# A change to a kernel

A Trainium2 kernel in Tile. Each change is traced through the code before it is run; then its result is given, and at the end why.

## The inputs

From the reference program:

~~~python
kernel_name = 'mk_seq_postln_d1_jaxref_r4_1a40e1'
_drawn_inputs = setup_inputs
def setup_inputs(seed: int=0):
    np.random.seed(seed)
    _w = jnp.asarray
    def _L0_attn_setup():
        import jax, jax.numpy as jnp
        import numpy as np
        import math
        B, N, E, D = (4, 2048, 256, 64)
        key = jax.random.key(seed)
        kx, kq, kk, kv, ko = jax.random.split(key, 5)
        x = jax.random.normal(kx, (B, N, E), dtype=jnp.float32)
        wq = jnp.sign(jax.random.normal(kq, (D, E), dtype=jnp.float32)) / math.sqrt(E)
        wk = jnp.sign(jax.random.normal(kk, (D, E), dtype=jnp.float32)) / math.sqrt(E)
        wv = jnp.sign(jax.random.normal(kv, (D, E), dtype=jnp.float32)) / math.sqrt(E)
        wo = jnp.sign(jax.random.normal(ko, (E, D), dtype=jnp.float32)) / math.sqrt(D)
        return {'x': x, 'wq': wq, 'wk': wk, 'wv': wv, 'wo': wo}
    _L0_attn_in = _L0_attn_setup()
    def _L0_ffn_setup():
        import jax, jax.numpy as jnp
        import numpy as np
        D_IN, D_HID = (256, 1024)
        def _ternary(key, shape):
            return jax.random.randint(key, shape, -1, 2).astype(jnp.float32)
        def _tlin(x, w, s):
            return jnp.einsum('bsi,oi->bso', x, w) * s
        key = jax.random.key(seed)
        ks = jax.random.split(key, 12)
        inv = lambda fan: 1.0 / np.sqrt(fan).astype(np.float32)
        return {'x': jax.random.normal(ks[0], (4, 512, D_IN), dtype=jnp.float32), 'w1_w': _ternary(ks[1], (D_HID, D_IN)), 'w1_s': jax.random.uniform(ks[2], (D_HID,), dtype=jnp.float32) * inv(D_IN), 'w2_w': _ternary(ks[3], (D_HID, D_IN)), 'w2_s': jax.random.uniform(ks[4], (D_HID,), dtype=jnp.float32) * inv(D_IN), 'h1_w': _ternary(ks[5], (D_HID, D_HID)), 'h1_s': jax.random.uniform(ks[6], (D_HID,), dtype=jnp.float32) * inv(D_HID), 'h2_w': _ternary(ks[7], (D_HID, D_HID)), 'h2_s': jax.random.uniform(ks[8], (D_HID,), dtype=jnp.float32) * inv(D_HID), 'w3_w': _ternary(ks[9], (D_IN, D_HID)), 'w3_s': jax.random.uniform(ks[10], (D_IN,), dtype=jnp.float32) * inv(D_HID)}
    _L0_ffn_in = _L0_ffn_setup()
    _d = {'L0_attn_x': _L0_attn_in['x'], 'L0_attn_wq': _L0_attn_in['wq'], 'L0_attn_wk': _L0_attn_in['wk'], 'L0_attn_wv': _L0_attn_in['wv'], 'L0_attn_wo': _L0_attn_in['wo'], 'L0_ffn_w1_w': _L0_ffn_in['w1_w'], 'L0_ffn_w1_s': _L0_ffn_in['w1_s'], 'L0_ffn_w2_w': _L0_ffn_in['w2_w'], 'L0_ffn_w2_s': _L0_ffn_in['w2_s'], 'L0_ffn_h1_w': _L0_ffn_in['h1_w'], 'L0_ffn_h1_s': _L0_ffn_in['h1_s'], 'L0_ffn_h2_w': _L0_ffn_in['h2_w'], 'L0_ffn_h2_s': _L0_ffn_in['h2_s'], 'L0_ffn_w3_w': _L0_ffn_in['w3_w'], 'L0_ffn_w3_s': _L0_ffn_in['w3_s']}
    _x0 = _d['L0_attn_x']
    _d['L0_attn_x'] = jax.random.normal(jax.random.fold_in(jax.random.key(seed), 1), (1, 4096, 256), dtype=_x0.dtype)
    del _x0
    return _d
def setup_inputs(seed=0):
    import zlib
    import numpy as np
    out = dict(_drawn_inputs(seed))
    spreads = {}
    factors = {'L0_ffn_w1_w': 8.0,
     'L0_ffn_w1_s': 8.0,
     'L0_ffn_w2_w': 8.0,
     'L0_ffn_w2_s': 8.0,
     'L0_ffn_h1_w': 8.0,
     'L0_ffn_h1_s': 8.0,
     'L0_ffn_h2_w': 8.0,
     'L0_ffn_h2_s': 8.0,
     'L0_ffn_w3_w': 8.0,
     'L0_ffn_w3_s': 8.0}
    for name, (base, spread) in spreads.items():
        noise = np.random.default_rng([zlib.crc32(name.encode()), seed]).standard_normal(out[name].shape)
        drawn = base * np.exp(spread * noise) if base else spread * noise
        out[name] = jnp.asarray(drawn.astype(out[name].dtype))
    for name, factor in factors.items():
        out[name] = (out[name] * factor).astype(out[name].dtype)
    return out
~~~

## The kernel

This version passes the check below. Parts that the changes do not touch are left out, as marked.

~~~python
import functools
import math
from collections import deque
from contextlib import ExitStack
import concourse.bass as bass
import concourse.tile as tile
from concourse import mybir
from concourse.masks import make_identity
from concourse._compat import with_exitstack
F32 = mybir.dt.float32
FR = mybir.dt.float32r
BF = mybir.dt.bfloat16
I32 = mybir.dt.int32
AF = mybir.ActivationFunctionType
ALU = mybir.AluOpType
AX = mybir.AxisListType
PSUM = bass.MemoryType.PSUM
DRAM = bass.MemoryType.DRAM
P = 128
B = 32
NTOK = 4096
E = 256
D = 64
H = 1024
T = 512
NT = NTOK // T
NP = NT // 2
NS = T // P
KE = E // P
KH = H // P
HK = KH // 2
EPS = 1e-5
WARM = 7
CSCALE = math.sqrt(3.0 / D)
SPREAD = 2.0**5
S1, S2, S3, S4, A11, A12, A22 = range(7)
AGAIN = [getattr(mybir.EngineType, e) for e in ("Activation", "PE", "DVE", "SP")]
@with_exitstack
def block_kernel(ctx: ExitStack, tc: tile.TileContext, a: dict, out: bass.AP):
    nc = tc.nc
    cp = ctx.enter_context(tc.tile_pool(name="const", bufs=1))
    def const(name, shape, dt=F32):
        return cp.tile(shape, dt, tag=name, name=name)
    s1 = const("s1", [P, KH])
    s2 = const("s2", [P, KH])
    hs1 = const("hs1", [P, KH])
    hs2 = const("hs2", [P, KH])
    s3 = const("s3", [P, E])
    ident = const("ident", [P, P])
    mhalf = const("mhalf", [P, NS])
    once = const("once", [P, 1])
    ones = const("ones", [P, 1])
    row = const("row", [1, P])
    eps = const("eps", [P, 1])
    inexact = const("inexact", [P, 1])
    m2hi = const("m2hi", [P, E], FR)
    m2lo = const("m2lo", [P, E], FR)
    flag = const("flag", [1, 1], I32)
    def rstd_of(pool, mv, tag, n=NS):
        r = pool.tile([P, NS], F32, tag=f"r{tag}", name=f"r{tag}")
        nc.vector.tensor_scalar(r[:, :n], mv[:, :n, 1], EPS, None, ALU.add)
        nc.gpsimd.tensor_tensor(r[:, :n], r[:, :n], mhalf[:, :n], ALU.pow)
        return r
    fast = ExitStack()
    fast.enter_context(tc.manual_schedule())
    dp = fast.enter_context(tc.tile_pool(name="dram", bufs=1, space=DRAM))
    bp = fast.enter_context(tc.tile_pool(name="banks", bufs=1, space=PSUM))
    wp = fast.enter_context(tc.tile_pool(name="weights", bufs=1))
    p1 = fast.enter_context(tc.tile_pool(name="one", bufs=1))
    p2 = fast.enter_context(tc.tile_pool(name="two", bufs=2))
    p3 = fast.enter_context(tc.tile_pool(name="three", bufs=3))
    bank = [bp.tile([P, T], F32, tag=f"bank{i}", name=f"bank{i}") for i in range(8)]
# ... lines 73 to 75 left out
    aux = [bank[6], bank[7]]
    def weight(name, shape):
        return wp.tile(shape, FR, tag=name, name=name)
    w1 = weight("w1", [P, KE, H])
    w2 = weight("w2", [P, KE, H])
    w3 = weight("w3", [P, KH, E])
    wq = weight("wq", [P, KE, P])
    stacks = weight("stk", [P, NT, T])
    stk = [stacks[:, t, :] for t in range(NT)]
    fb = [wp.tile([P, HK, T], F32, tag=f"f{i}", name=f"f{i}") for i in range(6)]
    ops = [(weight(f"hi{i}", [P, HK, T]), weight(f"lo{i}", [P, HK, T])) for i in range(3)]
    xT = wp.tile([P, 2, KE, T], F32, tag="xT", name="xT")
    sw = [
        dp.tile([7, 2, P, HK, T // 2], F32, tag=f"sw{i}", name=f"sw{i}") for i in range(2)
    ]
    x2 = {}
    def load_x(t, then=lambda d: None):
        x = p2.tile([P, NS, E], F32, tag="x", name=f"x{t}")
        for g in range(NS // 2):
            c = slice(2 * g, 2 * g + 2)
            then(nc.sync.dma_start(out=x[:, c, :], in_=a["x"][t][:, c, :]))
        return x
    def attention_out(t):
        ps = []
        for g in range(NS // 2):
            po = aux[g].rearrange("p (j e) -> p j e", j=2)
            for j in range(2):
                q = stk[t][:, (2 * g + j) * P : (2 * g + j + 1) * P]
                nc.tensor.matmul(po[:, j, :], q, m2hi, start=True, stop=False)
                nc.tensor.matmul(po[:, j, :], q, m2lo, start=False, stop=True)
            ps.append(po)
        return ps
    def norm_stats(us, mv, s0):
        st = p2.tile([P, 2, 6], F32, tag="bn", name="bn")
        for j, u in enumerate(us):
            nc.vector.bn_stats(st[:, j, :], u)
        for j in range(len(us)):
            nc.vector.bn_aggr(mv[:, s0 + j, :], st[:, j, :])
    def attend_norm(t, x, ps, pool):
        mv = p2.tile([P, NS, 2], F32, tag="mv1", name=f"mv1_{t}")
        y = pool.tile([P, NS, E], F32, tag=f"x2_{t // 2 % 2}", name=f"x2_{t}", bufs=2)
        r = {}
        x2[t] = y
        def add(g, j=slice(0, 2)):
            u = x[:, 2 * g : 2 * g + 2, :][:, j, :]
            nc.vector.tensor_tensor(u, u, ps[g][:, j, :], ALU.add)
        def stats(g):
            norm_stats([x[:, 2 * g + j, :] for j in range(2)], mv, 2 * g)
        def root(g):
            r[g] = rstd_of(p2, mv[:, 2 * g : 2 * g + 2, :], "a", 2)
        def norm(s, engine=nc.vector):
            engine.tensor_scalar(
                y[:, s, :], x[:, s, :], mv[:, s, 0:1],
                r[s // 2][:, s % 2 : s % 2 + 1], ALU.subtract, ALU.mult,
            )
        def norm_on_act(minus):
            for s in range(NS):
                nc.scalar.activation(
                    y[:, s, :], x[:, s, :], AF.Identity, bias=minus[:, s : s + 1], scale=1.0
                )
                nc.scalar.activation(
                    y[:, s, :], y[:, s, :], AF.Identity, scale=r[s // 2][:, s % 2 : s % 2 + 1]
                )
        def minus_mean():
            m = p2.tile([P, NS], F32, tag="mm", name=f"mm{t}")
            nc.vector.tensor_scalar(m, mv[:, :, 0], -1.0, None, ALU.mult)
            return m
        norm.on_act = norm_on_act, minus_mean
        return add, stats, root, norm
    def turn_on_pe(t, slot):
        hi, lo = slot
        j = t % 2
        def turn(s0, s1):
            for k in range(KE):
                for s in range(s0, s1):
                    nc.tensor.transpose(
                        aux[k][:, s * P : (s + 1) * P], x2[t][:, s, k * P : (k + 1) * P], ident
                    )
        def split(s0, s1):
            c = slice(s0 * P, s1 * P)
            for k in range(KE):
                h = hi[:, 2 * j + k, c]
                nc.scalar.copy(h, aux[k][:, c])
                nc.vector.tensor_tensor(
                    lo[:, 2 * j + k, c], aux[k][:, c], h.bitcast(F32), ALU.subtract
                )
# ... lines 162 to 176 left out
    def move(n):
        for _ in range(min(n, len(moves))):
            moves.popleft()()
    taken = [1]
    def next_slot():
        s = ops[taken[0] % 3]
        taken[0] += 1
        return s
    def convert(src):
        hi, lo = next_slot()
        for h in range(2):
            c = slice(2 * h, 2 * h + 2)
            nc.scalar.copy(hi[:, c, :], src[:, c, :])
            nc.vector.tensor_tensor(
                lo[:, c, :], src[:, c, :], hi[:, c, :].bitcast(F32), ALU.subtract
            )
        return hi, lo
    MOVES = 14
    FILL = {2: 2.0, 3: 4.0, 4: 1.5, 5: 3.5}
    PLACE = {A11: (0, 0), A12: (HK, 0), A22: (HK, T)}
    ORDER = [A11, A12, S2, S1, S3, A22, S4]
    wanted = deque((p, layer, m, h) for p in range(NP) for layer in range(2) for m in ORDER for h in range(2))
    held = deque()
    HELD = 5
    def block(layer, m, h):
        k0, o0 = PLACE[m]
        c = slice(o0 + h * T // 2, o0 + (h + 1) * T // 2)
        return a[f"h{layer + 1}"][:, k0 : k0 + HK, c]
    copies = deque((layer, m, h) for layer in range(2) for m in PLACE for h in range(2))
    products = [0]
    COPY = (1, 2, *range(8, 14), *range(15, 19))
    def copy():
        layer, m, h = copies.popleft()
        nc.sync.dma_start(out=sw[layer][m, h], in_=block(layer, m, h))
    def fetch(most=HELD):
        while wanted and len(held) < most:
            p, layer, m, h = wanted.popleft()
            w = p1.tile([P, HK, T // 2], FR, tag="ws", name=f"ws{m}", bufs=HELD)
            if p == 0 and m in PLACE:
                nc.gpsimd.dma_start(out=w, in_=block(layer, m, h))
            else:
                nc.sync.dma_start(out=w.bitcast(F32), in_=sw[layer][m, h])
            held.append(w)
    def product(ps, part, start):
        for h in range(2):
            w = held.popleft()
# ... lines 223 to 234 left out
        move(MOVES)
    def plus(dst, u, v, op=ALU.add, engine=nc.vector):
        engine.tensor_tensor(dst, u, v, op)
    background = deque()
# ... lines 239 to 258 left out
    def square_layer(xb, first, sc, tail, spare, ahead=None):
        ba, bb, bc, bd, b5, b6 = xb
        def gelu(dst, src, o):
            nc.scalar.activation(dst, src, AF.Gelu, scale=sc[:, o : o + 1])
        def both(h):
            c = slice(2 * h, 2 * h + 2)
            plus(ba[:, c], bb[:, c], ba[:, c], ALU.subtract)
            plus(b5[:, c], bd[:, c], ba[:, c], ALU.subtract)
        def c11(o):
            plus(b6[:, o], b6[:, o], be[o])
            gelu(b6[:, o], b6[:, o], o)
        def c22(o):
            plus(bb[:, o], bb[:, o], be[o])
            gelu(bb[:, o], bb[:, o], HK + o)
        def c12(o):
            plus(ba[:, o], ba[:, o], be[o])
            gelu(ba[:, o], ba[:, o], o)
# ... lines 276 to 280 left out
        for h in range(2):
            c = slice(2 * h, 2 * h + 2)
            plus(bb[:, c], bd[:, c], bb[:, c], ALU.subtract)
        for o in range(HK):
            nc.scalar.copy(b6[:, o], al[o])
        product(be, first[1], True)
        t1 = convert(ba)
        for h in range(2):
            c = slice(2 * h, 2 * h + 2)
            plus(bc[:, c], bc[:, c], b5[:, c], ALU.subtract)
        for o in range(HK):
            c11(o)
        product(al, t2, False)
        t3 = convert(bb)
        fill(spare[2])
        for o in range(HK):
            nc.scalar.copy(ba[:, o], al[o])
        product(be, t1, True)
        t4 = convert(bc)
        fill(spare[3])
        if for_act:
            for_act.popleft()()
        product(al, t3, False)
        x22 = convert(bd)
        fill(spare[4])
        for o in range(HK):
            nc.scalar.copy(bb[:, o], al[o])
        if for_act:
            for_act.popleft()()
        for o in range(HK):
            c22(o)
        product(al, t4, False)
        n1 = convert(b6)
        fill(spare[5])
        for o in range(HK):
            gelu(b5[:, o], al[o], HK + o)
        product(be, x22, False)
        n2 = convert(b5)
        if ahead:
            ahead(bb)
        for o in range(3):
            c12(o)
        return (b6, ba, b5, bb, bc, bd), (n1, n2), functools.partial(c12, 3)
    att = ExitStack()
    q1 = att.enter_context(tc.tile_pool(name="att1", bufs=1))
    q2 = att.enter_context(tc.tile_pool(name="att2", bufs=2))
    wkv = q1.tile([P, KE, P], F32, tag="wkv", name="wkv")
    wo = q1.tile([D, E], F32, tag="wo", name="wo")
    es = q1.tile([D, 2, D], F32, tag="es", name="es")
    V = 3 * D
    wvkq = q1.tile([P, KE, V], FR, tag="wvkq", name="wvkq")
    wq1 = q1.tile([P, KE, D], F32, tag="wq1", name="wq1")
    nc.sync.dma_start(out=wkv, in_=a["wkv"])
    xt = [fb[t // 2][:, 2 * (t % 2) : 2 * (t % 2) + 2, :] for t in range(NT)]
    last = {}
    for t in range(NT):
        for c in (slice(0, T // 2), slice(T // 2, T)) if t == 0 else (slice(0, T),):
            last[t] = nc.sync.dma_start(out=xt[t][:, :, c], in_=a["xt"][t][:, :, c])
        if t == 1:
            nc.sync.dma_start(out=wq1, in_=a["wq"][:, :, :D])
    make_identity(nc, ident)
    nc.gpsimd.memset(mhalf, -0.5)
    nc.gpsimd.memset(ones, 1.0)
    nc.gpsimd.memset(row, 1.0)
    nc.gpsimd.memset(eps, EPS)
    nc.scalar.activation(once, mhalf[:, :1], AF.Silu)
    nc.scalar.copy(wvkq[:, :, : 2 * D], wkv)
    nc.vector.scalar_tensor_tensor(
        xT[:, 0, :, : 2 * D], wkv, 0.0, wvkq[:, :, : 2 * D].bitcast(F32),
        ALU.add, ALU.not_equal, accum_out=inexact,
    )
    def raw_blocks(layer, k, raw, queue=nc.sync):
        w = a[f"h{layer + 1}"]
        return [
            queue.dma_start(
                out=raw[:, 2 * j : 2 * j + 2, :].rearrange("p b o -> p (b o)"),
                in_=w[:, k + j * HK, :],
            )
            for j in range(2)
        ]
    def sums(layer, k, raw):
        a11, a21, a12, a22 = (raw[:, i, :].bitcast(F32) for i in range(4))
        if layer == 0 and k < 2:
            so = [
                p1.tile([P, HK, T // 2], FR, tag="ws", name=f"so{layer}", bufs=HELD)
                .rearrange("p k o -> p (k o)").rearrange("p (m o) -> p m o", m=2)
                for _ in range(2)
            ]
        else:
            so = [
                p1.tile([P, 2, T], FR, tag="so", name=f"so{layer}", bufs=2) for _ in range(2)
            ]
        v = [s[:, i, :] for s in so for i in range(2)]
        def store(i):
            nc.gpsimd.dma_start(
                out=sw[layer][2 * i : 2 * i + 2, :, :, k, :].rearrange("m h p o -> p m h o"),
                in_=so[i].bitcast(F32).rearrange("p m (h o) -> p m h o", h=2),
            )
        def first():
            plus(v[0], a21, a22)
            plus(v[1], v[0].bitcast(F32), a11, ALU.subtract)
            store(0)
        def second():
            plus(v[2], a11, a21, ALU.subtract)
            plus(v[3], a12, v[1].bitcast(F32), ALU.subtract)
            store(1)
        return first, second
    xTr = xT.rearrange("p j k t -> p (j k) t")
    raws = fb[4], fb[5], xTr, fb[3]
    xs = {}
    _, last["raw0"] = raw_blocks(0, 0, raws[0])
    xs[0] = load_x(0)
    for name, dst in (("s1", s1), ("s2", s2), ("hs1", hs1), ("hs2", hs2)):
        nc.sync.dma_start(out=dst, in_=a[name])
    def after(d, t):
        tc.add_manual_dep(
            d.ins, last[t].ins.name,
            mybir.DependencyInfo(mybir.DependencyClass.Sync, mybir.DependencyReason.DATA),
            reason="after what is needed first",
        )
    after(nc.gpsimd.dma_start(out=wo, in_=a["wo"]), 5)
    for c in (slice(0, H // 2), slice(H // 2, H)):
        d = nc.gpsimd.dma_start(out=w1[:, :, c], in_=a["w1"][:, :, c])
        if not c.start:
            after(d, "raw0")
        last.setdefault("w1", d)
        last["w2"] = nc.gpsimd.dma_start(out=w2[:, :, c], in_=a["w2"][:, :, c])
    xs[1] = load_x(1, lambda d: after(d, "w1"))
    raw_blocks(0, 1, raws[1])
    nc.sync.dma_start(out=s3, in_=a["s3"].partition_broadcast(P))
    after(raw_blocks(0, 2, raws[2])[0], "w2")
    turn_of_acc = [5]
    def acc():
        turn_of_acc[0] += 1
        return bank[(turn_of_acc[0] - 1) % 6]
    pw = acc()
    for _ in range(WARM):
        nc.tensor.matmul(
            pw, nc.const_aps.tensor(1.0, [P, P], BF), nc.const_aps.tensor(1.0, [P, T], BF),
            start=True, stop=True,
        )
    pe = aux[0][:, :D]
    xh, xl, kv, pq = {}, {}, {}, {}
    home = [
        p1.tile([P, 2, T], F32, tag=tag, name=f"kv_{tag}", bufs=bufs)
        for tag, bufs in (("ws", HELD), ("so", 2), ("so", 2))
    ]
    def kv_place(t):
        if t < 2:
            kv[t] = q2.tile([P, NS, P], F32, tag="kv", name=f"kv{t}")
        else:
            kv[t] = home[t // 2 - 1][:, t % 2, :].rearrange("p (s c) -> p s c", s=NS)
    def keys_values(t):
        x = xt[t]
        pk = acc().rearrange("p (s c) -> p s c", s=NS)
        for s in range(NS):
            for k in range(KE):
                nc.tensor.matmul(
                    pk[:, s, :], x[:, k, s * P : (s + 1) * P], wkv[:, k, :],
                    start=(k == 0), stop=(k == KE - 1),
                )
        kv_place(t)
        for i in ((0,), (2,), (3, 4))[t]:
            halves(i)
        nc.scalar.copy(kv[t], pk)
    def with_queries(t):
        kv_place(t)
        q = stk[t].rearrange("p (s i d) -> p s i d", s=NS, i=2)
        for g in range(2):
            ps = acc()[:, : 2 * V].rearrange("p (s c) -> p s c", s=2)
            for j in range(2):
                s = 2 * g + j
                for i, part in enumerate((xh[t], xl[t])):
                    for k in range(KE):
                        nc.tensor.matmul(
                            ps[:, j, :], part[:, k, s * P : (s + 1) * P], wvkq[:, k, :],
                            start=(i == 0 and k == 0), stop=(i == 1 and k == KE - 1),
                        )
            c = slice(2 * g, 2 * g + 2)
            if g == 0:
                nc.scalar.copy(kv[t][:, c, :], ps[:, :, : 2 * D])
            nc.scalar.copy(q[:, c, 0, :], ps[:, :, 2 * D :])
            nc.vector.tensor_tensor(
                q[:, c, 1, :], ps[:, :, 2 * D :], q[:, c, 0, :].bitcast(F32), ALU.subtract
            )
            if g == 1:
                nc.vector.tensor_copy(kv[t][:, c, :], ps[:, :, : 2 * D])
    def turn_queries(t):
        ps = acc()
        for s in range(NS):
            c = slice(s * P, (s + 1) * P)
            nc.tensor.transpose(ps[:, c], stk[t][:, c].bitcast(F32), ident)
        pq[t] = ps
    def put_queries(t):
        nc.scalar.copy(stk[t], pq[t])
    places = [
        tuple(x[:, 2 * j : 2 * j + 2, :] for x in pair) for pair in ops for j in range(2)
    ]
    def halves(t):
        xh[t], xl[t] = places[t if t < 6 else t - 3]
        n = 2 if t in (WHOLE, WHOLE + 1) else 1
        for h in range(n):
            c = slice(h * T // n, (h + 1) * T // n)
            nc.scalar.copy(xh[t][:, :, c], xt[t][:, :, c])
            nc.vector.tensor_tensor(
                xl[t][:, :, c], xt[t][:, :, c], xh[t][:, :, c].bitcast(F32), ALU.subtract
            )
    def energy(t):
        for s in range(NS):
            nc.tensor.matmul(
                pe[:D], kv[t][:, s, :D], kv[t][:, s, D:P],
                start=(t == 0 and s == 0), stop=(t == NT - 1 and s == NS - 1),
            )
    def queries(t, ks=range(KE)):
        if t not in pq:
            pq[t] = acc()
        for k in ks:
            for i, part in enumerate((xh[t], xl[t])):
                nc.tensor.matmul(
                    pq[t], wq[:, k, :], part[:, k, :],
                    start=(k == 0 and i == 0), stop=(k == KE - 1 and i == 1),
                )
    def stack(t):
        nc.scalar.copy(stk[t], pq[t])
        nc.vector.tensor_tensor(
            stk[t][D:P], pq[t][D:P], stk[t][D:P].bitcast(F32), ALU.subtract
        )
    WHOLE = 3
    early = [*sums(0, 0, raws[0]), *sums(0, 1, raws[1])]
    for w in (wvkq[:, :, 2 * D :], wq[:, :, :D], wq[:, :, D:]):
        nc.vector.tensor_copy(w, wq1)
    for t in range(NT):
        if t < WHOLE:
            keys_values(t)
            continue
        if t + 2 < NT:
            halves(t + 2)
        elif t == NT - 1:
            early[0]()
        with_queries(t)
    queries(0)
    stack(0)
    halves(1)
    early[1]()
    for t in range(NT):
        energy(t)
    for j in range(2):
        nc.scalar.mul(es[:, j, :], pe[:D, :], CSCALE)
    turn_queries(3)
    pm = aux[1][:, :E]
    nc.tensor.matmul(pm, es.rearrange("e c d -> e (c d)"), wo, start=True, stop=True)
    nc.scalar.copy(m2hi, pm)
    nc.vector.tensor_tensor(m2lo, pm, m2hi.bitcast(F32), ALU.subtract)
    queries(1)
    put_queries(3)
    po = attention_out(0)
    for t in range(4, NT):
        turn_queries(t)
        put_queries(t)
    queries(2)
    add, stats, root, norm = attend_norm(0, xs[0], po, p2)
    for j in range(2):
        add(0, j)
    stats(0)
    root(0)
    for j in range(2):
        add(1, j)
    norm(0)
    norm(1)
    stats(1)
    root(1)
    slot = next_slot()
    turn, split = turn_on_pe(0, slot)
    turn(0, 2)
    split(0, 2)
    norm(2)
    norm(3)
    stack(1)
    stack(2)
    def gate_products(ps, w, o, slot, j, c=slice(0, T)):
        for k in range(KE):
            for i, part in enumerate(slot):
                nc.tensor.matmul(
                    ps[:, c], w[:, k, o * P : (o + 1) * P], part[:, 2 * j + k, c],
                    start=(k == 0 and i == 0), stop=(k == KE - 1 and i == 1),
                )
    def first_products(two, o, slot, c):
        for i, part in enumerate(slot):
            for k in range(KE):
                for ps, w in two:
                    nc.tensor.matmul(
                        ps[:, c], w[:, k, o * P : (o + 1) * P], part[:, k, c],
                        start=(k == 0 and i == 0), stop=(k == KE - 1 and i == 1),
                    )
    def gate(i, xb):
        j, o = divmod(i, KH)
        pa, pb = ring[i % 3]
        g = xb[2 * (o // HK) + j][:, o % HK]
        nc.scalar.activation(g, pa, AF.Silu, scale=s1[:, o : o + 1])
        nc.vector.scalar_tensor_tensor(g, pb, s2[:, o : o + 1], g, ALU.mult, ALU.mult)
    steps = {}
    xb = (fb[0], fb[1], fb[2], fb[3], fb[4], fb[5])
    for o in range(3):
        first_products([*zip(ring[o], (w1, w2))], o, slot, slice(0, T // 2))
        if o == 1:
            turn(2, 4)
            split(2, 4)
            early[2]()
            early[3]()
    for o in range(3):
        for ps, w in zip(ring[o], (w1, w2)):
            gate_products(ps, w, o, slot, 0, slice(T // 2, T))
    att.close()
    late = fast.enter_context(tc.tile_pool(name="late", bufs=2))
    po = attention_out(1)
    add, stats, root, norm = attend_norm(1, xs[1], po, p2)
    raw_blocks(0, 3, raws[3])
    nc.gpsimd.dma_start(out=w3, in_=a["w3"])
    gate(0, xb)
    gate(1, xb)
    add(0)
    gate(2, xb)
    add(1)
    for g in range(2):
        stats(g)
        root(g)
    turn, split = turn_on_pe(1, slot)
    for i in range(3, 2 * KH):
        for ps, w in zip(ring[i % 3], (w1, w2)):
# ... lines 610 to 617 left out
        if i in (11, 14):
            t = 2 + i // 14
            steps[t] = attend_norm(t, xs[t], attention_out(t), late)
            steps[t][0](0)
            steps[t][0](1)
        if i == 4:
            first = [convert(xb[0])]
# ... lines 625 to 630 left out
        if i == 7:
            raw_blocks(1, 0, xTr, nc.gpsimd)
            xs[2] = load_x(2)
            xs[3] = load_x(3)
        if i in (4, 14):
            fetch(4 if i == 4 else HELD)
        if i == 14:
            raw_blocks(1, 1, stacks[:, 0:4, :], nc.gpsimd)
    later_raws = xTr, stacks[:, 0:4, :]
    def second_sums(k):
        both = []
        def begin():
            both.extend(sums(1, k, later_raws[k % 2]))
            both[0]()
        def end():
            both[1]()
            if k + 2 < HK:
                raw_blocks(1, k + 2, later_raws[k % 2], nc.gpsimd)
        return [(1.4, begin), (1.4, end)]
    CH = 1024
    checks = [(a["wq"], wq, KE * P)] + [
        (a[n], w, w.shape[1] * w.shape[2]) for n, w in (("w1", w1), ("w2", w2), ("w3", w3))
    ]
    pieces = [
        (src, w, c, min(CH, n - c)) for src, w, n in checks for c in range(0, n, CH)
    ] + [(a[n], None, c, CH) for n in ("h1", "h2") for c in range(0, KH * H, CH)]
    assert all(n <= CH for *_, n in pieces)
    ND = len(pieces) + 4
    differ = p1.tile([P, ND], F32, tag="differ", name="differ")
    mag = p1.tile([P, 2], F32, tag="mag", name="mag")
    mag3 = p1.tile([P, 2, 2], F32, tag="mag3", name="mag3")
    magr = p1.tile([P, 2, 2], FR, tag="magr", name="magr")
    def stage(i):
        src, w, c, n = pieces[i]
        st = p1.tile([P, CH], F32, tag="so", name="stage", bufs=2)
        nc.gpsimd.dma_start(out=st[:, :n], in_=src.rearrange("p k o -> p (k o)")[:, c : c + n])
        return st
    def compare(i, st):
        src, w, c, n = pieces[i]
        if w is not None:
            nc.vector.scalar_tensor_tensor(
                st[:, :n], st[:, :n], 0.0,
                w.rearrange("p k o -> p (k o)")[:, c : c + n].bitcast(F32),
                ALU.add, ALU.not_equal, accum_out=differ[:, i : i + 1],
            )
            return
        layer = int(src is a["h2"])
        m = mag[:, layer : layer + 1]
        if c == 0:
            nc.vector.tensor_reduce(m, st, AX.X, ALU.max, apply_absolute_value=True)
            nc.vector.tensor_scalar(mag3[:, layer, 0:1], m, 1.0, None, ALU.mult)
            nc.vector.tensor_scalar(mag3[:, layer, 1:2], m, 3.0, None, ALU.mult)
            nc.vector.tensor_copy(magr[:, layer, :], mag3[:, layer, :])
            nc.vector.tensor_tensor(
                differ[:, ND - 4 + 2 * layer : ND - 2 + 2 * layer], mag3[:, layer, :],
                magr[:, layer, :].bitcast(F32), ALU.not_equal,
            )
        sg = stacks[:, 0:2, :].rearrange("p t q -> p (t q)")
        nc.scalar.sign(sg, st)
        nc.vector.scalar_tensor_tensor(
            st, sg.bitcast(F32), m, st, ALU.mult, ALU.not_equal, accum_out=differ[:, i : i + 1]
        )
    mvo = p1.tile([P, NT * NS, 2], F32, tag="mvo", name="mvo")
    def last_products(i, part, s):
        ps = (al, be)[i // 2][s]
        k0 = (0, HK, HK, 0)[i]
        for k in range(HK):
            for q in range(2):
                nc.tensor.matmul(
                    ps[:, :E], part[q][:, k, s * P : (s + 1) * P], w3[:, k0 + k, :],
                    start=i % 2 == 0 and k == 0 and q == 0,
                    stop=i % 2 == 1 and k == HK - 1 and q == 1, skip_group_check=True,
                )
    def scaled(t, s):
        ps = (al, be)[t % 2][s]
        d = p2.tile([P, E], F32, tag="d", name=f"d{t}", bufs=4)
        nc.vector.tensor_tensor(d, ps[:, :E], s3, ALU.mult)
        return d
    def take(t, s, engine=nc.gpsimd):
        y = x2[t]
        engine.tensor_tensor(y[:, s, :], y[:, s, :], scaled(t, s), ALU.add)
    def out_norm(t):
        y = x2[t]
        r = {}
        def root(ss):
            norm_stats([y[:, s, :] for s in ss], mvo[:, t * NS : (t + 1) * NS, :], ss[0])
            rs = rstd_of(
                p3, mvo[:, t * NS + ss[0] : t * NS + ss[-1] + 1, :], "o", len(ss)
            )
            r.update({s: rs[:, i : i + 1] for i, s in enumerate(ss)})
        def norm(s, engine=nc.vector):
            engine.tensor_scalar(
                y[:, s, :], y[:, s, :], mvo[:, t * NS + s, 0:1], r[s],
                ALU.subtract, ALU.mult,
            )
        def store(s0, s1, queue=nc.sync):
            queue.dma_start(out=out[t][:, s0:s1, :], in_=y[:, s0:s1, :])
        return root, norm, store
    def end_jobs(t, engine=nc.gpsimd, queue=nc.gpsimd):
        root, norm, store = out_norm(t)
        def half(s):
            root([s, s + 1])
            for i in (s, s + 1):
                norm(i, engine)
            if s:
                store(0, NS, queue)
        return [(1.3, functools.partial(half, s)) for s in (0, 2)]
    def attend_jobs(t, on_act=False):
        add, stats, root, norm = steps[t]
        def half(g):
            stats(g)
            root(g)
            if on_act:
                if g:
                    norms, minus = norm.on_act
                    for_act.append(functools.partial(norms, minus()))
                return
            for s in (2 * g, 2 * g + 1):
                norm(s, nc.gpsimd)
        def turn(s):
            for i in (s, s + 1):
                nc.vector.transpose(xs[t][:, i, :], x2[t][:, i, :])
            if s:
                move_blocks(t, xs[t])
                if on_act:
                    move(len(moves))
# ... lines 757 to 761 left out
    def next_check():
        i = next_check.done
        if len(staged) == 2 or (staged and staged[-1][0] == len(pieces) - 1):
            compare(*staged.popleft())
        if next_check.done < len(pieces):
            staged.append((i, stage(i)))
            next_check.done += 1
    next_check.done = 0
    check_job = next_check
    most = p1.tile([P, 4], F32, tag="most", name="most")
    low, high, fine, some = (most[:, i : i + 1] for i in range(4))
    ok = p1.tile([P, NT * NS], F32, tag="ok", name="ok")
    def bounds(step):
        if step == 0:
            nc.vector.tensor_reduce(some, mvo[:, : (NT - 2) * NS, 1], AX.X, ALU.max)
        if step == 1:
            nc.tensor.transpose(aux[0][:1, :P], some, ident)
            nc.vector.tensor_reduce(most[:1, 3:4], aux[0][:1, :P], AX.X, ALU.max)
        if step == 2:
            nc.tensor.matmul(aux[1][:, :1], row, most[:1, 3:4], start=True, stop=True)
            nc.vector.tensor_scalar(low, aux[1][:, :1], 1.0 / SPREAD, None, ALU.mult)
            nc.vector.tensor_scalar(high, aux[1][:, :1], SPREAD, None, ALU.mult)
        if step == 3:
            assert next_check.done == len(pieces) and not staged
            nc.vector.tensor_reduce(some, differ, AX.X, ALU.add)
            plus(some, some, inexact)
            nc.vector.tensor_scalar(fine, some, 0.0, None, ALU.is_le)
            n = (NT - 2) * NS
            within(ok[:, :n], mvo[:, :n, 1], fine)
    def within(dst, var, so_far):
        nc.vector.tensor_scalar(dst, var, low, so_far, ALU.is_ge, ALU.mult)
        nc.vector.scalar_tensor_tensor(dst, var, high, dst, ALU.is_le, ALU.mult)
    called = [0]
    def ask(n):
        n = min(n, len(pieces) + 2 - called[0])
        checks_due[0] += n
        called[0] += n
    made = {}
    def ahead(src):
        hi, lo = made[2] = stacks[:, :HK, :], stacks[:, HK:, :]
        for h in range(2):
            c = slice(2 * h, 2 * h + 2)
            nc.scalar.copy(hi[:, c, :], src[:, c, :])
            nc.gpsimd.tensor_tensor(
                lo[:, c, :], src[:, c, :], hi[:, c, :].bitcast(F32), ALU.subtract
            )
    for p in range(NP):
        ta, tb = 2 * p, 2 * p + 1
        if p > 0:
            first = []
            ask(1)
            for i in range(2 * KH):
# ... lines 814 to 824 left out
                if i in (4, 8):
                    first.append(convert(xb[0 if i == 4 else 2]))
                if p + 1 < NP and i in (6, 11):
                    t = ta + 2 + int(i == 11)
                    steps[t] = attend_norm(
                        t, xs[t], attention_out(t), (p2, late)[(p + 1) % 2]
                    )
                    steps[t][0](0)
                    steps[t][0](1)
                if i in (9, 10, 12, 13):
                    fill(1.2)
                if p == NP - 1 and i in (11, 13, 15):
                    bounds((i - 11) // 2)
        spare = [FILL, FILL]
# ... lines 839 to 887 left out
    def minus_mean(t, ss):
        nm = p3.tile([P, 2], F32, tag="minus", name="minus")
        n = t * NS + ss[0]
        nc.vector.tensor_scalar(
            nm[:, : len(ss)], mvo[:, n : n + len(ss), 0], -1.0, None, ALU.mult
        )
        return [nm[:, i : i + 1] for i in range(len(ss))]
    def norm_on_act(t, s, minus, r):
        y = x2[t][:, s, :]
        nc.scalar.activation(y, y, AF.Identity, bias=minus, scale=1.0)
        nc.scalar.activation(y, y, AF.Identity, scale=r)
    def statistics(t, ss):
        norm_stats([x2[t][:, s, :] for s in ss], mvo[:, t * NS : (t + 1) * NS, :], ss[0])
    def roots(t, ss):
        rs = rstd_of(p3, mvo[:, t * NS + ss[0] : t * NS + ss[-1] + 1, :], "o", len(ss))
        return [(m, rs[:, i : i + 1]) for i, m in enumerate(minus_mean(t, ss))]
    def root_on_act(t, s):
        var, r, e = (p3.tile([P, 1], F32, tag=n, name=n) for n in ("var", "rr", "re"))
        mv = mvo[:, t * NS + s, 1:2]
        nc.scalar.activation(r, mv, AF.Sqrt, bias=eps)
        nc.vector.tensor_scalar(var, mv, EPS, None, ALU.add)
        return r, [
            functools.partial(nc.vector.reciprocal, r, r),
            functools.partial(nc.vector.scalar_tensor_tensor, e, r, var, r, ALU.mult, ALU.mult),
            functools.partial(nc.vector.tensor_scalar, e, e, -0.5, 1.5, ALU.mult, ALU.add),
            functools.partial(nc.vector.tensor_tensor, r, r, e, ALU.mult),
        ]
    def store(t, s0, s1):
        nc.sync.dma_start(out=out[t][:, s0:s1, :], in_=x2[t][:, s0:s1, :])
# ... lines 917 to 964 left out
    st = p2.tile([P, 2, 6], F32, tag="bn", name="bn")
# ... lines 966 to 977 left out
    nc.tensor.matmul(pf, some, ones, start=True, stop=True)
# ... lines 979 to 990 left out
def general(tc, a, out, c):
    nc = tc.nc
    with (
        tc.tile_pool(name="gw", bufs=1) as wp,
        tc.tile_pool(name="gp", bufs=2) as p2,
        tc.tile_pool(name="gacc", bufs=5, space=PSUM) as acc,
        tc.tile_pool(name="gpe", bufs=1, space=PSUM) as one,
        tc.tile_pool(name="gaux", bufs=2, space=PSUM) as aux,
    ):
        def weight(name):
            w = wp.tile(list(a[name].shape), F32, tag=f"g{name}", name=f"g{name}")
            nc.sync.dma_start(out=w, in_=a[name])
            return w
        wq, w1, w2, h1, h2, w3 = (weight(n) for n in ("wq", "w1", "w2", "h1", "h2", "w3"))
        wkv, wo = weight("wkv"), weight("wo")
        pe = one.tile([P, D], F32, tag="gpe", name="gpe")
        for t in range(NT):
            xt = p2.tile([P, KE, T], F32, tag="gxt", name="gxt")
            nc.sync.dma_start(out=xt, in_=a["xt"][t])
            for s in range(NS):
                ps = acc.tile([P, T], F32, tag="acc", name="gkv")
# ... lines 1012 to 1016 left out
                kv = p2.tile([P, P], F32, tag="gkv", name="gkv")
# ... lines 1018 to 1022 left out
        es = wp.tile([D, D], F32, tag="ges", name="ges")
        nc.scalar.mul(es, pe[:D], CSCALE)
        pm = acc.tile([P, T], F32, tag="acc", name="gpm")
        nc.tensor.matmul(pm[:D, :E], es, wo, start=True, stop=True)
        m2 = wp.tile([D, E], F32, tag="gm2", name="gm2")
        nc.scalar.copy(m2, pm[:D, :E])
        def layer_norm(dst, u):
            mv = p2.tile([P, 1, 2], F32, tag="gmv", name="gmv")
            st = p2.tile([P, 6], F32, tag="gbn", name="gbn")
            nc.vector.bn_stats(st, u)
            nc.vector.bn_aggr(mv[:, 0, :], st)
            var = p2.tile([P, 1], F32, tag="gvar", name="gvar")
            r = p2.tile([P, 1], F32, tag="gr", name="gr")
            e = p2.tile([P, 1], F32, tag="ge", name="ge")
# ... lines 1037 to 1046 left out
        def products(w, o, src, nk):
            ps = acc.tile([P, T], F32, tag="acc", name="gps")
            for k in range(nk):
                nc.tensor.matmul(
                    ps, w[:, k, o * P : (o + 1) * P], src[:, k, :],
                    start=(k == 0), stop=(k == nk - 1),
                )
            return ps
        def gelu_layer(src, w, sc):
            h = p2.tile([P, KH, T], F32, tag="gh", name="gh")
            for o in range(KH):
                ps = products(w, o, src, KH)
                nc.scalar.activation(h[:, o, :], ps, AF.Gelu, scale=sc[:, o : o + 1])
            return h
        for t in range(NT):
            xt = p2.tile([P, KE, T], F32, tag="gxt", name="gxt")
            x = p2.tile([P, NS, E], F32, tag="gx", name="gx", bufs=1)
            nc.sync.dma_start(out=xt, in_=a["xt"][t])
            nc.sync.dma_start(out=x, in_=a["x"][t])
            q = p2.tile([D, T], F32, tag="gq", name="gq", bufs=1)
            pq = products(wq, 0, xt, KE)
            nc.scalar.copy(q, pq[:D])
            xT = p2.tile([P, KE, T], F32, tag="gxT", name="gxT", bufs=1)
            for s in range(NS):
                po = aux.tile([P, E], F32, tag="aux", name="gpo")
# ... lines 1072 to 1076 left out
                for k in range(KE):
                    pt = aux.tile([P, P], F32, tag="aux", name="gpt")
                    nc.tensor.transpose(pt, x[:, s, k * P : (k + 1) * P], c["ident"])
                    nc.vector.tensor_copy(xT[:, k, s * P : (s + 1) * P], pt)
            h = p2.tile([P, KH, T], F32, tag="gh", name="gh")
            for o in range(KH):
                pa = products(w1, o, xT, KE)
                pb = products(w2, o, xT, KE)
                g = p2.tile([P, T], F32, tag="gg", name="gg")
# ... lines 1086 to 1091 left out
            y = p2.tile([P, NS, E], F32, tag="gy", name="gy", bufs=1)
            for s in range(NS):
                ps = acc.tile([P, E], F32, tag="acc", name="gpy")
# ... lines 1095 to 1103 left out
def _chunks(w):
    o, i = w.shape
    return w.T.reshape(i // P, P, o).transpose(1, 0, 2)
def kernel(**inputs):
# ... lines 1108 to 1112 left out
    wq, wk, wv, wo = (v[f"attn_w{c}"] for c in "qkvo")
# ... lines 1114 to 1132 left out
    for name, arr in arrays.items():
        arr = np.ascontiguousarray(arr)
        given[f"in_{name}"] = arr
        args[name] = nc.dram_tensor(
            f"in_{name}", arr.shape, mybir.dt.from_np(arr.dtype), kind="ExternalInput"
        ).ap()
    out = nc.dram_tensor("out", (NT, P, NS, E), F32, kind="ExternalOutput").ap()
# ... lines 1140 to 1145 left out
~~~

## The check

Each version is built for the chip and then run in the instruction-level simulator with its race detector on. The run must end, and the outputs must be finite and agree with the reference within bounds. A version can fail by a data race, a semaphore race, a deadlock, NaN or inf, wrong values, a read of memory that it has not written, or a refusal by the build. The simulator fills memory that was never written with NaN and refuses most reads of bytes that still belong to an earlier tile. Tile gives a tile its slot at its first write; tiles of one tag take their slots in the order in which the code first writes them, while other ready work may be reordered; a deadlock over slots is found when the kernel is built.

## Change 1, to the kernel above

~~~diff
--- before.py
+++ after.py
@@ -30,7 +30,7 @@
 KH = H // P
 HK = KH // 2
 EPS = 1e-5
-WARM = 7
+WARM = 6
 CSCALE = math.sqrt(3.0 / D)
 SPREAD = 2.0**5
 S1, S2, S3, S4, A11, A12, A22 = range(7)
@@ -52,7 +52,7 @@
     ones = const("ones", [P, 1])
     row = const("row", [1, P])
     eps = const("eps", [P, 1])
-    inexact = const("inexact", [P, 1])
+    inexact = const("inexact", [P, 2])
     m2hi = const("m2hi", [P, E], FR)
     m2lo = const("m2lo", [P, E], FR)
     flag = const("flag", [1, 1], I32)
@@ -79,7 +79,6 @@
     w1 = weight("w1", [P, KE, H])
     w2 = weight("w2", [P, KE, H])
     w3 = weight("w3", [P, KH, E])
-    wq = weight("wq", [P, KE, P])
     stacks = weight("stk", [P, NT, T])
     stk = [stacks[:, t, :] for t in range(NT)]
     fb = [wp.tile([P, HK, T], F32, tag=f"f{i}", name=f"f{i}") for i in range(6)]
@@ -99,10 +98,13 @@
         ps = []
         for g in range(NS // 2):
             po = aux[g].rearrange("p (j e) -> p j e", j=2)
-            for j in range(2):
-                q = stk[t][:, (2 * g + j) * P : (2 * g + j + 1) * P]
-                nc.tensor.matmul(po[:, j, :], q, m2hi, start=True, stop=False)
-                nc.tensor.matmul(po[:, j, :], q, m2lo, start=False, stop=True)
+            for i, m in enumerate((m2hi, m2lo)):
+                for j in range(2):
+                    q = stk[t][:, (2 * g + j) * P : (2 * g + j + 1) * P]
+                    nc.tensor.matmul(
+                        po[:, j, :], q, m, start=(i == 0 and j == 0), stop=(i == 1 and j == 1),
+                        skip_group_check=True,
+                    )
             ps.append(po)
         return ps
     def norm_stats(us, mv, s0):
@@ -325,18 +327,21 @@
     q1 = att.enter_context(tc.tile_pool(name="att1", bufs=1))
     q2 = att.enter_context(tc.tile_pool(name="att2", bufs=2))
     wkv = q1.tile([P, KE, P], F32, tag="wkv", name="wkv")
-    wo = q1.tile([D, E], F32, tag="wo", name="wo")
-    es = q1.tile([D, 2, D], F32, tag="es", name="es")
+    wo = q1.tile([P, E], F32, tag="wo", name="wo")
+    es = q1.tile([P, 2, D], F32, tag="es", name="es")
+    WHOLE = 4
     V = 3 * D
     wvkq = q1.tile([P, KE, V], FR, tag="wvkq", name="wvkq")
     wq1 = q1.tile([P, KE, D], F32, tag="wq1", name="wq1")
-    nc.sync.dma_start(out=wkv, in_=a["wkv"])
     xt = [fb[t // 2][:, 2 * (t % 2) : 2 * (t % 2) + 2, :] for t in range(NT)]
     last = {}
-    for t in range(NT):
-        for c in (slice(0, T // 2), slice(T // 2, T)) if t == 0 else (slice(0, T),):
-            last[t] = nc.sync.dma_start(out=xt[t][:, :, c], in_=a["xt"][t][:, :, c])
-        if t == 1:
+    for k in range(KE):
+        nc.sync.dma_start(out=xt[0][:, k, :], in_=a["xt"][0][:, k, :])
+        if k == 0:
+            nc.sync.dma_start(out=wkv, in_=a["wkv"])
+    for t in range(1, NT):
+        last[t] = nc.sync.dma_start(out=xt[t], in_=a["xt"][t])
+        if t == WHOLE - 1:
             nc.sync.dma_start(out=wq1, in_=a["wq"][:, :, :D])
     make_identity(nc, ident)
     nc.gpsimd.memset(mhalf, -0.5)
@@ -345,10 +350,14 @@
     nc.gpsimd.memset(eps, EPS)
     nc.scalar.activation(once, mhalf[:, :1], AF.Silu)
     nc.scalar.copy(wvkq[:, :, : 2 * D], wkv)
-    nc.vector.scalar_tensor_tensor(
-        xT[:, 0, :, : 2 * D], wkv, 0.0, wvkq[:, :, : 2 * D].bitcast(F32),
-        ALU.add, ALU.not_equal, accum_out=inexact,
-    )
+    def exact(i, src, c):
+        nc.vector.scalar_tensor_tensor(
+            xT[:, 0, :, c], src, 0.0, wvkq[:, :, c].bitcast(F32),
+            ALU.add, ALU.not_equal, accum_out=inexact[:, i : i + 1],
+        )
+    exact(0, wkv, slice(0, 2 * D))
+    nc.vector.tensor_copy(wvkq[:, :, 2 * D :], wq1)
+    exact(1, wq1, slice(2 * D, V))
     def raw_blocks(layer, k, raw, queue=nc.sync):
         w = a[f"h{layer + 1}"]
         return [
@@ -398,7 +407,8 @@
             mybir.DependencyInfo(mybir.DependencyClass.Sync, mybir.DependencyReason.DATA),
             reason="after what is needed first",
         )
-    after(nc.gpsimd.dma_start(out=wo, in_=a["wo"]), 5)
+    for j in range(2):
+        after(nc.gpsimd.dma_start(out=wo[j * D : (j + 1) * D], in_=a["wo"]), 5)
     for c in (slice(0, H // 2), slice(H // 2, H)):
         d = nc.gpsimd.dma_start(out=w1[:, :, c], in_=a["w1"][:, :, c])
         if not c.start:
@@ -409,7 +419,7 @@
     raw_blocks(0, 1, raws[1])
     nc.sync.dma_start(out=s3, in_=a["s3"].partition_broadcast(P))
     after(raw_blocks(0, 2, raws[2])[0], "w2")
-    turn_of_acc = [5]
+    turn_of_acc = [7]
     def acc():
         turn_of_acc[0] += 1
         return bank[(turn_of_acc[0] - 1) % 6]
@@ -433,15 +443,14 @@
     def keys_values(t):
         x = xt[t]
         pk = acc().rearrange("p (s c) -> p s c", s=NS)
-        for s in range(NS):
-            for k in range(KE):
+        for k in range(KE):
+            for s in range(NS):
                 nc.tensor.matmul(
                     pk[:, s, :], x[:, k, s * P : (s + 1) * P], wkv[:, k, :],
-                    start=(k == 0), stop=(k == KE - 1),
+                    start=(k == 0 and s == 0), stop=(k == KE - 1 and s == NS - 1),
+                    skip_group_check=True,
                 )
         kv_place(t)
-        for i in ((0,), (2,), (3, 4))[t]:
-            halves(i)
         nc.scalar.copy(kv[t], pk)
     def with_queries(t):
         kv_place(t)
@@ -457,14 +466,11 @@
                             start=(i == 0 and k == 0), stop=(i == 1 and k == KE - 1),
                         )
             c = slice(2 * g, 2 * g + 2)
-            if g == 0:
-                nc.scalar.copy(kv[t][:, c, :], ps[:, :, : 2 * D])
+            nc.scalar.copy(kv[t][:, c, :], ps[:, :, : 2 * D])
             nc.scalar.copy(q[:, c, 0, :], ps[:, :, 2 * D :])
             nc.vector.tensor_tensor(
                 q[:, c, 1, :], ps[:, :, 2 * D :], q[:, c, 0, :].bitcast(F32), ALU.subtract
             )
-            if g == 1:
-                nc.vector.tensor_copy(kv[t][:, c, :], ps[:, :, : 2 * D])
     def turn_queries(t):
         ps = acc()
         for s in range(NS):
@@ -477,8 +483,8 @@
         tuple(x[:, 2 * j : 2 * j + 2, :] for x in pair) for pair in ops for j in range(2)
     ]
     def halves(t):
-        xh[t], xl[t] = places[t if t < 6 else t - 3]
-        n = 2 if t in (WHOLE, WHOLE + 1) else 1
+        xh[t], xl[t] = places[t - WHOLE]
+        n = 2 if t == WHOLE else 1
         for h in range(n):
             c = slice(h * T // n, (h + 1) * T // n)
             nc.scalar.copy(xh[t][:, :, c], xt[t][:, :, c])
@@ -487,57 +493,61 @@
             )
     def energy(t):
         for s in range(NS):
+            h = slice(D * (s % 2), D * (s % 2 + 1))
             nc.tensor.matmul(
-                pe[:D], kv[t][:, s, :D], kv[t][:, s, D:P],
-                start=(t == 0 and s == 0), stop=(t == NT - 1 and s == NS - 1),
-            )
-    def queries(t, ks=range(KE)):
+                pe[h], kv[t][:, s, :D], kv[t][:, s, D:P],
+                start=(t == 0 and s < 2), stop=(t == NT - 1 and s >= NS - 2),
+            )
+    def two_queries(t, steps=range(4)):
         if t not in pq:
-            pq[t] = acc()
-        for k in ks:
-            for i, part in enumerate((xh[t], xl[t])):
+            pq[t] = pq[t + 1] = acc()
+        for i in steps:
+            c, k = slice((i // 2) * T // 2, (i // 2 + 1) * T // 2), i % 2
+            for j in range(2):
                 nc.tensor.matmul(
-                    pq[t], wq[:, k, :], part[:, k, :],
-                    start=(k == 0 and i == 0), stop=(k == KE - 1 and i == 1),
+                    pq[t][j * D : (j + 1) * D, c], wq1[:, k, :], xt[t + j][:, k, c],
+                    start=(k == 0), stop=(k == KE - 1),
                 )
     def stack(t):
-        nc.scalar.copy(stk[t], pq[t])
-        nc.vector.tensor_tensor(
-            stk[t][D:P], pq[t][D:P], stk[t][D:P].bitcast(F32), ALU.subtract
-        )
-    WHOLE = 3
+        up, down = (slice(0, D), slice(D, P))[:: 1 - 2 * (t % 2)]
+        nc.scalar.copy(stk[t][up], pq[t][up])
+        yield
+        nc.vector.tensor_tensor(stk[t][down], pq[t][up], stk[t][up].bitcast(F32), ALU.subtract)
+        yield
     early = [*sums(0, 0, raws[0]), *sums(0, 1, raws[1])]
-    for w in (wvkq[:, :, 2 * D :], wq[:, :, :D], wq[:, :, D:]):
-        nc.vector.tensor_copy(w, wq1)
     for t in range(NT):
         if t < WHOLE:
             keys_values(t)
             continue
-        if t + 2 < NT:
-            halves(t + 2)
-        elif t == NT - 1:
-            early[0]()
+        if t == WHOLE:
+            halves(t)
+            halves(t + 1)
+        elif t + 1 < NT:
+            halves(t + 1)
         with_queries(t)
-    queries(0)
-    stack(0)
-    halves(1)
-    early[1]()
+    two_queries(0)
+    early[0]()
+    for _ in stack(0):
+        pass
+    stack1 = stack(1)
+    next(stack1)
     for t in range(NT):
         energy(t)
-    for j in range(2):
-        nc.scalar.mul(es[:, j, :], pe[:D, :], CSCALE)
-    turn_queries(3)
+    two_queries(2, [0])
+    nc.scalar.mul(es, pe.unsqueeze(1).to_broadcast([P, 2, D]), CSCALE)
+    early[1]()
     pm = aux[1][:, :E]
     nc.tensor.matmul(pm, es.rearrange("e c d -> e (c d)"), wo, start=True, stop=True)
     nc.scalar.copy(m2hi, pm)
     nc.vector.tensor_tensor(m2lo, pm, m2hi.bitcast(F32), ALU.subtract)
-    queries(1)
-    put_queries(3)
+    next(stack1)
+    turn_queries(WHOLE)
     po = attention_out(0)
-    for t in range(4, NT):
+    put_queries(WHOLE)
+    for t in range(WHOLE + 1, NT):
         turn_queries(t)
         put_queries(t)
-    queries(2)
+    two_queries(2, range(1, 4))
     add, stats, root, norm = attend_norm(0, xs[0], po, p2)
     for j in range(2):
         add(0, j)
@@ -555,8 +565,9 @@
     split(0, 2)
     norm(2)
     norm(3)
-    stack(1)
-    stack(2)
+    for t in (2, 3):
+        for _ in stack(t):
+            pass
     def gate_products(ps, w, o, slot, j, c=slice(0, T)):
         for k in range(KE):
             for i, part in enumerate(slot):
@@ -648,7 +659,7 @@
                 raw_blocks(1, k + 2, later_raws[k % 2], nc.gpsimd)
         return [(1.4, begin), (1.4, end)]
     CH = 1024
-    checks = [(a["wq"], wq, KE * P)] + [
+    checks = [
         (a[n], w, w.shape[1] * w.shape[2]) for n, w in (("w1", w1), ("w2", w2), ("w3", w3))
     ]
     pieces = [
@@ -784,7 +795,8 @@
         if step == 3:
             assert next_check.done == len(pieces) and not staged
             nc.vector.tensor_reduce(some, differ, AX.X, ALU.add)
-            plus(some, some, inexact)
+            for i in range(2):
+                plus(some, some, inexact[:, i : i + 1])
             nc.vector.tensor_scalar(fine, some, 0.0, None, ALU.is_le)
             n = (NT - 2) * NS
             within(ok[:, :n], mvo[:, :n, 1], fine)
~~~

### Trace

1. The diff, hunk by hunk.
- `WARM` goes from 7 to 6; `inexact` becomes `[P, 2]`; the `wq` tile is removed.
- `attention_out`: one group per aux bank, with part order m2hi then m2lo.
- Loads: `wo` and `es` get 128 partitions, `WHOLE` = 4, `xt[0]` is split by k, and `wq1` comes after `xt[3]`.
- `exact` is called twice; `wvkq[:, :, 2D:]` is filled earlier; `wo` is loaded twice.
- `turn_of_acc` starts at 7. `keys_values` runs k outermost with one start per bank.
- `with_queries` uses ACT for both kv copies. `halves` uses `places[t - WHOLE]`.
- `energy` alternates partition halves. `two_queries` replaces `queries`. `stack` becomes a generator.
- The schedule of early sums, stacks and turns changes. `checks` loses wq, and step 3 adds two inexact columns.

2. `keys_values`: does a single start suffice for four column ranges? Trip k=0, s=0 has `start` true with M=128. The Trainium skill's PSUM page says such a matmul clears the bits of the whole 2 KiB bank on the quadrants written. Then s=1,2,3 at k=0 find clear bits and overwrite, and k=1, s=0..3 find set bits and add. The last trip, k=1 s=3, carries stop, which the same page gives no observable effect. Values are right, and `skip_group_check=True` is on the call.

3. `attention_out`: `po` is `[P, 2, 256]`, one full bank. (i=0,j=0) clears, (0,1) overwrites the other 256 columns, and (1,0) and (1,1) add. The bank index is g, so aux[0] and aux[1] are separate.

4. Accumulator banks, with counter 7: `pw` bank 1; kv0..kv3 banks 2,3,4,5; `with_queries(4)` 0,1; (5) 2,3; (6) 4,5; (7) 0,1; `two_queries(0)` bank 2; `two_queries(2)` bank 3; `turn_queries(4..7)` banks 4,5,0,1. Bank 3 holds a half-finished pq[2] from `two_queries(2, [0])`. Does anything land there before `stack(3)`? The turns use 4,5,0,1, and the next writers are `first_products`, coded after both stacks. So nothing intrudes, whatever `ring` in the left-out lines is.

5. `two_queries`, steps 0..3: (c=0,k=0), (c=0,k=1), (c=1,k=0), (c=1,k=1). For each, j=0 writes partitions 0..63 and j=1 64..127. Could the second start clear the other token block's bits? The zero region is bank × quadrants written; 0..63 and 64..127 share no quadrant. Could start at c=1 hurt c=0? By step 2 the c=0 sum is complete, and clearing touches bits, not data. Operands: `wq1[:, k, :]` is [128, 64] F32 and `xt` [128, 256] F32; both have the same dtype, and N is 256. The output starts at partition 0 or 64, legal column tiles.

6. `xt[0..3]` live in fb[0] and fb[1]. Are they still there for `two_queries(2, range(1, 4))`? The raws go to fb[4], fb[5], xTr and fb[3], and gate writes into fb[0] and fb[1] come later in the code, so Tile orders them behind the reads. fb[3] holds xt[6] and xt[7]; its raw load is also after `halves(7)`.

7. `stack`: t=0 gives up=0..63, down=64..127; t=1 reverses the pair, so up=64..127, matching where j=1 wrote. The hi part lands in `up` and the difference in `down`. For odd t the rows are lo above hi; does the product still hold? `m2hi` and `m2lo` come from `es` with two equal copies along c, so both row halves hold the same matrix and the order is immaterial.
   Legality: the VectorE subtract takes PSUM and SBUF inputs at the same start, with the output 64 partitions away. Only one input is in SBUF, so the two-SBUF-quadrant hang condition does not arise. A 64-partition operand starts at 0 or 64, inside the array of partitions.

8. Generator completion: `stack1` gets two `next` calls, the ACT copy and then the DVE subtract. Both precede `attention_out(1)`. `stack(0)` is exhausted by its loop before `attention_out(0)`; `stack(2)` and `stack(3)` likewise before their use at i=11 and i=14.

9. `energy`: s=0,2 go to pe[0:64] and s=1,3 to pe[64:128]. Starts are at t=0, s=0 and s=1, different quadrants, so neither clears the other; t=7, s=2,3 stop. Every pe row is written, so `es` reads no NaN. `es` is [128,2,64]; the matmul contracts all 128 rows against `wo` loaded twice, giving the sum of both half sums times wo. That equals the earlier 64-row product. Both DMAs of `wo` fill disjoint halves, and `last[5]` exists, since the loop runs t=1..7.

10. `halves`: t=4 calls halves(4) and halves(5), t=5 calls 6, t=6 calls 7, t=7 none. Places 0..3 are ops[0] and ops[1], all in range. `slot` is ops[1] and its first two blocks held t=6; `split(0, 2)` follows the reads by `with_queries(6)` in code order.

11. Slots: tag ws has 5, holding home[0] (kv 2,3) plus four early sums tiles. home[0] is first written in `keys_values(2)`, before `early[0]`, and is freed after `energy(3)`. Tag so has 2, home[1] and home[2], first written at t=4 and t=6 and freed after energy(5) and energy(7). `early[0]` and `early[1]` need only raw0, whose sync DMA has no wait on PE. No ring of waits appears.

12. `exact`: each call writes its own inexact column, and columns 0..127 and 128..191 of xT lie within T. raw_blocks(0,2) reuses xT afterwards and is ordered behind these writes. DVE now waits for `wq1` early; that DMA is on sync ahead of everything that needs DVE, so progress holds. Both inexact columns are written before step 3 reads them.

13. Checks: pieces go from 1+2+2+2+8+8=23 to 22, ND=26, and `ask` caps at 24 calls. `compare` of the h pieces is one call sooner and overwrites `stacks[:, 0:2]`. Could that hit `later_raws` while layer-1 sums still read it? The later `ask` calls and the fill body are left out (compare is printed here); the one printed ask is `ask(1)` under `p > 0`, by when the p=0 products have needed the layer-1 sums. Nothing printed shows a clash.

14. Space: the `wq` tile's 1 KiB is returned, and wo and es keep their bytes per partition. Remaining uses of `wq` in the printed code are in general and kernel under their own names.

15. Weighing: no printed line yields a fault. The riskiest new access is the pair of open groups in one bank at partitions 0..63 and 64..127 in `two_queries` and `energy`, with no group-check skip; it is closed by the zero region being quadrant-wise and by `pq[t][j * D : (j + 1) * D, c]`. The forecast is that the version passes, with residual doubt about the shifted checks and the cross-partition subtract.

Verdict before the run: it passes the check (chance of passing: 80 in 100).

### Result

The version passed the check. It also gave the right result on a Trainium2 chip.

## Why change 1 passed

A near version read memory that it had not written, or went out of bounds:

~~~text
RuntimeError: Attempt to read data for sbuf tensor stk_103 (id: 24) accessed memory that's uninitialized
~~~

From that version to this one:

~~~diff
--- before.py
+++ after.py
@@ -31,5 +31,5 @@
 HK = KH // 2
 EPS = 1e-5
-WARM = 7
+WARM = 6
 CSCALE = math.sqrt(3.0 / D)
 SPREAD = 2.0**5
@@ -357,4 +357,6 @@
         )
     exact(0, wkv, slice(0, 2 * D))
+    nc.vector.tensor_copy(wvkq[:, :, 2 * D :], wq1)
+    exact(1, wq1, slice(2 * D, V))
     def raw_blocks(layer, k, raw, queue=nc.sync):
         w = a[f"h{layer + 1}"]
@@ -418,5 +420,5 @@
     nc.sync.dma_start(out=s3, in_=a["s3"].partition_broadcast(P))
     after(raw_blocks(0, 2, raws[2])[0], "w2")
-    turn_of_acc = [5]
+    turn_of_acc = [7]
     def acc():
         turn_of_acc[0] += 1
@@ -465,12 +467,9 @@
                         )
             c = slice(2 * g, 2 * g + 2)
-            if g == 0:
-                nc.scalar.copy(kv[t][:, c, :], ps[:, :, : 2 * D])
+            nc.scalar.copy(kv[t][:, c, :], ps[:, :, : 2 * D])
             nc.scalar.copy(q[:, c, 0, :], ps[:, :, 2 * D :])
             nc.vector.tensor_tensor(
                 q[:, c, 1, :], ps[:, :, 2 * D :], q[:, c, 0, :].bitcast(F32), ALU.subtract
             )
-            if g == 1:
-                nc.vector.tensor_copy(kv[t][:, c, :], ps[:, :, : 2 * D])
     def turn_queries(t):
         ps = acc()
@@ -513,5 +512,7 @@
         up, down = (slice(0, D), slice(D, P))[:: 1 - 2 * (t % 2)]
         nc.scalar.copy(stk[t][up], pq[t][up])
+        yield
         nc.vector.tensor_tensor(stk[t][down], pq[t][up], stk[t][up].bitcast(F32), ALU.subtract)
+        yield
     early = [*sums(0, 0, raws[0]), *sums(0, 1, raws[1])]
     for t in range(NT):
@@ -520,6 +521,4 @@
             continue
         if t == WHOLE:
-            nc.vector.tensor_copy(wvkq[:, :, 2 * D :], wq1)
-            exact(1, wq1, slice(2 * D, V))
             halves(t)
             halves(t + 1)
@@ -528,6 +527,9 @@
         with_queries(t)
     two_queries(0)
-    stack(0)
     early[0]()
+    for _ in stack(0):
+        pass
+    stack1 = stack(1)
+    next(stack1)
     for t in range(NT):
         energy(t)
@@ -539,4 +541,5 @@
     nc.scalar.copy(m2hi, pm)
     nc.vector.tensor_tensor(m2lo, pm, m2hi.bitcast(F32), ALU.subtract)
+    next(stack1)
     turn_queries(WHOLE)
     po = attention_out(0)
@@ -563,6 +566,7 @@
     norm(2)
     norm(3)
-    stack(1)
-    stack(2)
+    for t in (2, 3):
+        for _ in stack(t):
+            pass
     def gate_products(ps, w, o, slot, j, c=slice(0, T)):
         for k in range(KE):
~~~

The easiest place to break is the coverage of `stacks`. With `WHOLE` = 4, `with_queries` and `put_queries` fill `stk[4]` to `stk[7]`, so tiles 0 to 3 depend wholly on `stack`. `attention_out(t)` reads every row of `stk[t]`, and `steps[t] = attend_norm(t, xs[t], attention_out(t), late)` runs with t = 2 at i = 11 and t = 3 at i = 14.

In the passing version `for _ in stack(0)` fills tile 0, the two `next(stack1)` calls fill both halves of tile 1, and `for t in (2, 3)` runs `stack(t)` to its end. Because `stack` is now a generator, each call also needs that draining before its writes are traced.

The near version calls `stack(0)`, `stack(1)` and `stack(2)` only. `two_queries(2)` does leave tile 3's queries in the bank, as `pq[t] = pq[t + 1] = acc()`, but nothing copies them to `stk[3]`. Its message names `stk_103` as uninitialized; it does not name the reading instruction, which is likely the matmul in `attention_out(3)`.

The deciding rule is stated in the check: a version can fail by a read of memory that it has not written. The message confirms it for this tile. The missing index comes from the code.

The trace in hindsight. The forecast was right. Step 8 decided it: it counted both `next` calls on `stack1` and placed the drained `stack(2)` and `stack(3)` before i = 11 and i = 14, which is where the near version lacked tile 3. Step 7 supports it by showing that the two halves of each `stk` tile are both written. Recounted: banks in step 4, the places in step 10, and 22 pieces with `ND` 26 in step 13 all agree with the code. Step 13 rested partly on left-out lines for the later `ask` calls and the fill bodies. The pass, together with the right chip result, settles the two doubts kept in step 15: the shifted checks and the subtract across partition halves.

To carry over. When a change regroups per-tile producers into pairs or turns a helper into a generator, list every index that a consumer reads and match each with a call that really runs the writes, to the last `yield`.
